# Grouped-query attention with rotary embedding, then a top-two mixture of experts

A Trainium2 kernel in Tile, and a series of changes to it. Each change is traced through the code, then its result is given.

The attention half runs as a list of timed steps that `manual_schedule` issues in sorted order: normalise, project, rotate, transpose queries and keys on TensorE, take row maxima, exponentiate on ScalarE and multiply by the values. Queries and keys are held as a rounded F32R part and a remainder, laid side by side so that one matmul sums their products. The router then picks two experts for each token, and GpSimd scatters one record per choice into per-expert regions of `slots`; `block_table` derives the blocks of 256 records after the first `NSEL` from the counts in `cum`. Blocks below `NFULL` are computed whole, later blocks compute tile 0 under `If(in_use > b)`, and their second tiles run only under `If(large > b)`. Each block gathers rows by indirect DMA, runs gate, up and down matmuls, and adds into `sums`; Tile derives the waits from the order in which the tiles are written and read.

## The inputs

The reference program's inputs, by name, type and shape:

~~~text
L0_attn_x: float32 [8, 256, 256]
L0_attn_Wq: float32 [256, 256]
L0_attn_Wk: float32 [256, 64]
L0_attn_Wv: float32 [256, 64]
L0_attn_Wo: float32 [256, 256]
L0_attn_b_out: float32 [256]
L0_ffn_w_router: float32 [8, 256]
L0_ffn_wg: float32 [8, 640, 256]
L0_ffn_wu: float32 [8, 640, 256]
L0_ffn_wd: float32 [8, 256, 640]
L0_ffn_sg: float32 [2, 640, 256]
L0_ffn_su: float32 [2, 640, 256]
L0_ffn_sd: float32 [2, 256, 640]
~~~

## The kernel

This version passes the check below.

~~~python
from contextlib import ExitStack
import concourse.bass as bass
import concourse.tile as tile
from concourse import mybir
from concourse.bass import ts
from concourse.masks import make_identity
from concourse._compat import with_exitstack
F32 = mybir.dt.float32
F32R = mybir.dt.float32r
BF16 = mybir.dt.bfloat16
I32 = mybir.dt.int32
AF = mybir.ActivationFunctionType
ALU = mybir.AluOpType
AX = mybir.AxisListType
PSUM = bass.MemoryType.PSUM
P = 128
EPS = 1e-5
NEG = -1e30
HD = 8
HB = 32
RB = 64
KS = HB + 2
KR = KS + 2
EB = 256
@with_exitstack
def attn_moe_kernel(
    ctx: ExitStack,
    tc: tile.TileContext,
    x: bass.AP,
    wq: bass.AP,
    wk: bass.AP,
    wv: bass.AP,
    wo: bass.AP,
    b_out: bass.AP,
    wr: bass.AP,
    shared: bass.AP,
    routed: bass.AP,
    rope: bass.AP,
    out: bass.AP,
):
    nc = tc.nc
    B, T, D = x.shape
    KC = D // P
    TT = T // P
    NT = B * TT
    NH = D // HD
    NSEL = routed.shape[0] // P
    WR = routed.shape[1]
    I = WR // 3 // KC
    IC = I // P
    WS = shared.shape[1]
    IS = WS // 3 // KC
    ISC = IS // P
    G = 4
    NKV = NH // G
    NK = NKV * HD
    NC = NKV // G
    J = P // RB
    NS = NKV // J
    QSCALE = HD**-0.5
    FT = 4
    NTOK = NT * P
    ET = EB // P
    RW = 4
    NBLK = (2 * NTOK - NSEL) // EB + NSEL
    NFULL = 2 * NTOK // EB
    const = ctx.enter_context(tc.tile_pool(name="const", bufs=1))
    keep = ctx.enter_context(tc.tile_pool(name="keep", bufs=1))
    dram = ctx.enter_context(
        tc.tile_pool(name="dram", bufs=1, space=bass.MemoryType.DRAM)
    )
    small = ctx.enter_context(tc.tile_pool(name="small", bufs=4))
    shared_pool = ctx.enter_context(tc.tile_pool(name="shared", bufs=1))
    ps_mm = ctx.enter_context(tc.tile_pool(name="ps_mm", bufs=5, space=PSUM))
    ps_tp = ctx.enter_context(tc.tile_pool(name="ps_tp", bufs=2, space=PSUM))
    ps_av = ctx.enter_context(tc.tile_pool(name="ps_av", bufs=1, space=PSUM))
    early = ExitStack()
    aconst = early.enter_context(tc.tile_pool(name="aconst", bufs=1))
    work = early.enter_context(tc.tile_pool(name="work", bufs=2))
    xs = keep.tile([P, NT, D], F32, name="xs")
    records = keep.tile([P, NT, 2, RW], I32, name="records")
    rows = dram.tile([NTOK, D], F32, name="rows")
    NSLOT = NSEL * NTOK + (NBLK - NSEL) * EB
    NREG = -(-NSLOT // (16 * EB)) * 16
    slots = dram.tile([NREG * EB, RW], I32, name="slots")
    sums = dram.tile([NTOK + EB, D], F32, name="sums")
    ident = const.tile([P, P], F32, name="ident")
    make_identity(nc, ident)
    def load_x(b):
        nc.sync.dma_start(
            out=xs[:, ts(b, TT), :], in_=x[b].rearrange("(t p) d -> p t d", p=P)
        )
    load_x(0)
    wqkv = aconst.tile([P, KC, D + 2 * NK], F32, name="wqkv")
    for w, lo, n in ((wq, 0, D), (wk, D, NK), (wv, D + NK, NK)):
        nc.scalar.dma_start(
            out=wqkv[:, :, lo : lo + n], in_=w.rearrange("(k p) n -> p k n", p=P)
        )
    ropes = aconst.tile([P, 2, TT, HD], F32, name="ropes")
    nc.scalar.dma_start(out=ropes, in_=rope)
    for b in range(1, B):
        load_x(b)
    wo_sb = aconst.tile([P, KC, D], F32, name="wo_sb")
    nc.scalar.dma_start(out=wo_sb, in_=wo.rearrange("(k p) n -> p k n", p=P))
    bias = aconst.tile([P, D], F32, name="bias")
    nc.scalar.dma_start(out=bias, in_=b_out.partition_broadcast(P))
    wr_sb = const.tile([P, KC, NSEL], F32, name="wr_sb")
    nc.scalar.dma_start(out=wr_sb, in_=wr)
    mask = aconst.tile([P, P], BF16, name="mask")
    nc.gpsimd.memset(mask, 0.0)
    nc.gpsimd.affine_select(
        out=mask,
        in_=mask,
        pattern=[[-1, P]],
        compare_op=ALU.is_ge,
        fill=NEG,
        base=0,
        channel_multiplier=1,
    )
    ident_b = aconst.tile([P, P], BF16, name="ident_b")
    nc.vector.tensor_copy(ident_b, ident)
    ident_r = aconst.tile([P, P], F32R, name="ident_r")
    nc.vector.tensor_copy(ident_r, ident)
    NQ = NH // 2 * HB
    qs_of = [aconst.tile([P, NS // 2, NQ + HB], F32R, name=f"qs_{i}") for i in range(TT)]
    ks_of = [aconst.tile([P, NS, J, RB], F32R, name=f"ks_{i}") for i in range(TT)]
    qAs, ksts = (
        [aconst.tile([P, n, T], F32R, name=f"{name}_{i}") for i in range(3)]
        for name, n in (("qA", NS * G), ("kst", NS))
    )
    v_aug = {}
    def clear_operands(i):
        ks, qs = ks_of[i].bitcast(F32), qs_of[i].bitcast(F32)
        nc.gpsimd.memset(ks[:, :, :, HB:], 0.0)
        nc.gpsimd.memset(ks[:, :, :, KS:KR], 1.0)
        nc.gpsimd.memset(qs[:, :, NQ:], 0.0)
    def clear_values(i):
        for tt in range(TT):
            t = v_aug[i * TT + tt] = aconst.tile([P, NKV, 32], F32, name=f"v_aug{i}_{tt}")
            nc.gpsimd.memset(t, 0.0)
            nc.gpsimd.memset(t[:, :, HD : HD + 1], 1.0)
    half = const.tile([P, FT], F32, name="half")
    nc.gpsimd.memset(half, -0.5)
    ws_sb = const.tile([P, WS], F32, name="ws_sb")
    def set_up_router():
        nonlocal order, ones, before, upto, region0, fills, blocks, cum, unused
        order = const.tile([P, NSEL], F32, name="order")
        for e in range(NSEL):
            nc.gpsimd.memset(order[:, e : e + 1], float(NSEL - e))
        ones = const.tile([P, P], BF16, name="ones")
        before = const.tile([P, P], BF16, name="before")
        nc.gpsimd.memset(ones, 1.0)
        nc.gpsimd.affine_select(
            out=before,
            in_=ones,
            pattern=[[1, P]],
            compare_op=ALU.is_gt,
            fill=0.0,
            base=0,
            channel_multiplier=-1,
        )
        upto = const.tile([P, 2 * NSEL, 2 * NSEL], F32, name="upto")
        nc.gpsimd.memset(upto, 1.0)
        nc.gpsimd.affine_select(
            out=upto,
            in_=upto,
            pattern=[[1, 2 * NSEL], [-1, 2 * NSEL]],
            compare_op=ALU.is_ge,
            fill=0.0,
            base=0,
            channel_multiplier=0,
        )
        def counter(name, *pattern, base=0):
            sizes = [n for _, n in pattern]
            i = const.tile([P, *sizes], I32, name=f"{name}_i")
            nc.gpsimd.iota(i, pattern=[*map(list, pattern)], base=base, channel_multiplier=0)
            f = const.tile([P, *sizes], F32, name=name)
            nc.vector.tensor_copy(f, i)
            return f
        region0 = counter("region0", (NTOK, NSEL))
        fills = counter("fills", (-P, 2), (EB, NTOK // EB - 1), base=EB + P)
        blocks = counter("blocks", (1, NBLK - NSEL))
        cum = const.tile([P, NT + 1, NSEL], BF16, name="cum")
        nc.vector.memset(cum[:, 0, :], 0.0)
        unused = aconst.tile([NREG, EB, RW], I32, name="unused")
        nc.gpsimd.memset(unused, 0)
        nc.gpsimd.iota(
            unused[:, :, 1], pattern=[[1, EB]], base=NTOK, channel_multiplier=0
        )
        nc.gpsimd.memset(records, 0)
        nc.gpsimd.iota(
            records[:, :, :, 0], pattern=[[P, NT], [0, 2]], base=0, channel_multiplier=1
        )
        nc.gpsimd.iota(
            records[:, :, :, 1], pattern=[[1, NT], [0, 2]], base=0, channel_multiplier=NT
        )
    order = ones = before = upto = region0 = fills = blocks = cum = unused = None
    def moments(mv, i, src):
        st = small.tile([P, 6], F32, tag="st", name="st")
        nc.vector.bn_stats(st, src)
        nc.vector.bn_aggr(mv[:, i, :], st)
    def rstd(mv, n):
        r = small.tile([P, n], F32, tag=f"rstd{n}", name="r")
        nc.gpsimd.tensor_scalar(r, mv[:, :, 1], EPS, None, ALU.add)
        nc.gpsimd.tensor_tensor(r, r, half[:, 0:n], ALU.pow)
        return r
    def normed(dst, src, mv, r, i):
        nc.vector.tensor_scalar(
            dst, src, mv[:, i, 0:1], r[:, i : i + 1], ALU.subtract, ALU.mult
        )
    timeline = []
    def at(when, step, *args):
        timeline.append((when, len(timeline), step, args))
    held = {}
    def clear_slots():
        nc.scalar.dma_start(out=slots.rearrange("(p r) c -> p r c", r=EB), in_=unused)
    PIECES = 8
    def load_shared(i):
        some = ts(i, WS // PIECES)
        nc.scalar.dma_start(out=ws_sb[:, some], in_=shared[:, some])
    def norm1(b):
        mv = small.tile([P, TT, 2], F32, tag="mv1", name=f"mv1_{b}", bufs=2)
        for tt in range(TT):
            moments(mv, tt, xs[:, b * TT + tt, :])
        held["mv1", b] = mv, rstd(mv, TT)
    def normed1(b):
        mv, r = held.pop(("mv1", b))
        for tt in range(TT):
            xn = work.tile([P, D], F32, tag="xn", name=f"xn{b}_{tt}")
            normed(xn, xs[:, b * TT + tt, :], mv, r, tt)
            held["xn", b, tt] = xn
    def transposed(b, tt):
        xn = held.pop(("xn", b, tt))
        pt = ps_tp.tile([P, KC, P], F32, tag="tp", name=f"pxn{b}_{tt}")
        for k in range(KC):
            nc.tensor.transpose(pt[:, k, :], xn[:, ts(k, P)], ident)
        xnT = work.tile([P, KC, P], F32, tag="xnT", name=f"xnT{b}_{tt}")
        nc.scalar.copy(xnT, pt)
        held["xnT", b, tt] = xnT
    def copier(b):
        return nc.scalar.copy if b < 2 else nc.vector.tensor_copy
    NHK = (D + NK) // HD
    H2 = HD // 2
    def project(b, tt):
        xnT = held.pop(("xnT", b, tt))
        pq = ps_tp.tile([P, D + 2 * NK], F32, tag="tp", name=f"pq{b}_{tt}")
        for k in range(KC):
            nc.tensor.matmul(
                pq,
                lhsT=xnT[:, k, :],
                rhs=wqkv[:, k, :],
                start=(k == 0),
                stop=(k == KC - 1),
            )
        nc.scalar.copy(
            v_aug[b % 3 * TT + tt][:, :, 0:HD],
            pq[:, D + NK :].rearrange("p (h d) -> p h d", d=HD),
        )
        heads = pq[:, 0 : D + NK].rearrange("p (h d) -> p h d", d=HD)
        ra = work.tile([P, NHK, HD], F32, tag="ra", name=f"ra{b}_{tt}", bufs=1)
        rb = work.tile([P, NHK, HD], F32, tag="rb", name=f"rb{b}_{tt}", bufs=1)
        cos, sin = ropes[:, 0, tt, :], ropes[:, 1, tt, :]
        nc.vector.tensor_tensor(
            ra, heads, cos.unsqueeze(1).to_broadcast([P, NHK, HD]), ALU.mult
        )
        for to, of in ((0, H2), (H2, 0)):
            nc.vector.tensor_tensor(
                rb[:, :, to : to + H2],
                heads[:, :, of : of + H2],
                sin[:, to : to + H2].unsqueeze(1).to_broadcast([P, NHK, H2]),
                ALU.mult,
            )
        full = work.tile([P, NHK, HD], F32, tag="full", name=f"full{b}_{tt}")
        engine = nc.vector if b == 0 and tt > 0 else nc.gpsimd
        engine.tensor_tensor(full, ra, rb, ALU.add)
        held["qs", b, tt] = full
    def split(b, tt, i):
        full = held["qs", b, tt]
        if i == 0:
            to = ks_of[tt][:, :, :, 0:HB].rearrange(
                "p c j (b a d) -> p (c j) b a d", b=2, a=2, d=HD
            )
            of = full[:, NH:, :].unsqueeze(2).to_broadcast([P, NKV, 2, HD])
            pairs = [(to[:, :, :, 0, :], to[:, :, :, 1, :], of)]
        else:
            c, b2 = divmod(i - 1, 2)
            to = qs_of[tt][:, c // 2, 0:NQ].rearrange(
                "p (g j e a b d) -> p e j g a b d", g=G, j=J, e=2, a=2, b=2
            )[:, c % 2]
            of = full[:, ts(c, J * G), :].rearrange("p (j g) d -> p j g d", g=G)
            pairs = [(to[:, :, :, 0, b2, :], to[:, :, :, 1, b2, :], of)]
        engine = nc.vector if b == 0 and tt > 0 else nc.gpsimd
        for low, high, of in pairs:
            engine.tensor_copy(high, of)
            engine.tensor_tensor(low, of, high, ALU.subtract)
    def keysT(b, tt):
        ks = ks_of[tt]
        pt = ps_tp.tile([P, NS, P], F32, tag="tp", name=f"pkT{b}_{tt}")
        for c in range(NS):
            nc.tensor.matmul(
                pt[:, c, :],
                lhsT=ks[:, c].rearrange("p j r -> p (j r)"),
                rhs=ident_r,
                start=True,
                stop=True,
            )
        copier(b - 1)(ksts[b % 3][:, :, ts(tt, P)], pt)
    def queriesT(b, tt, c):
        qs = qs_of[tt]
        pt = ps_tp.tile([P, G, P], F32, tag="tp", name=f"pqT{b}_{tt}_{c}")
        for g in range(G):
            lo = (2 * J * g + c % 2) * HB
            nc.tensor.matmul(
                pt[:, g, :],
                lhsT=qs[:, c // 2, lo : lo + P],
                rhs=ident_r,
                start=True,
                stop=True,
            )
        nc.scalar.copy(qAs[b % 3][:, ts(c, G), ts(tt, P)], pt)
    def half_of(j, rows):
        return slice(j * RB, j * RB + rows)
    def maxima_of(tt):
        ng = 512 // ((tt + 1) * P)
        return [(c, g0, ng) for c in range(NS) for g0 in range(0, G, ng)]
    def maxima(b, tt, c, g0, ng):
        qA, kst = qAs[b % 3], ksts[b % 3]
        if ("nmx", b, tt) not in held:
            held["nmx", b, tt] = small.tile(
                [P, J, NS, G], F32, tag="nmx", name=f"nmx{b}_{tt}", bufs=2
            )
        nmx = held["nmx", b, tt]
        width = (tt + 1) * P
        sc = [ps_mm.tile([P, ng, width], F32, tag="mm", name="sc") for j in range(J)]
        for g in range(ng):
            for j in range(J):
                nc.tensor.matmul(
                    sc[j][:, g, :],
                    lhsT=qA[half_of(j, KS), c * G + g0 + g, ts(tt, P)],
                    rhs=kst[half_of(j, KS), c, 0:width],
                    start=(g == 0),
                    stop=False,
                )
        for j in range(J):
            nc.tensor.matmul(
                sc[j][:, :, width - P :],
                lhsT=ident_b,
                rhs=mask.unsqueeze(1).to_broadcast([P, ng, P]),
                start=False,
                stop=True,
            )
            nc.vector.tensor_reduce(
                nmx[:, j, c, g0 : g0 + ng], sc[j], AX.X, ALU.max, negate=True
            )
    def split_shift(b, tt):
        nmx = held.pop(("nmx", b, tt))
        nhl = small.tile([P, J, 2, NS * G], F32R, tag="nhl", name=f"nhl{b}_{tt}", bufs=2)
        nmx = nmx.rearrange("p j c g -> p j (c g)")
        nc.vector.tensor_copy(nhl[:, :, 1, :], nmx)
        nc.vector.tensor_tensor(nhl[:, :, 0, :], nmx, nhl[:, :, 1, :], ALU.subtract)
        held["nhl", b, tt] = nhl
    def shiftT(b, tt):
        nhl = held.pop(("nhl", b, tt))
        pm = ps_tp.tile([2 * NH, P], F32, tag="tp", name=f"pm{b}_{tt}")
        nc.tensor.matmul(
            pm,
            lhsT=nhl.rearrange("p j a n -> p (j a n)"),
            rhs=ident_r,
            start=True,
            stop=True,
        )
        nm = work.tile([2 * NH, P], F32R, tag="nm", name=f"nm{b}_{tt}")
        nc.vector.tensor_copy(nm, pm)
        for j in range(J):
            nc.sync.dma_start(
                out=qAs[b % 3][j * RB + KS : j * RB + KR, :, ts(tt, P)].bitcast(F32),
                in_=nm[ts(j, 2 * NS * G), :].bitcast(F32),
            )
    def weights_of(b, c, s, t):
        sc = [ps_mm.tile([P, G, P], F32, tag="mm", name="scT") for j in range(J)]
        for j in range(J):
            nc.tensor.matmul(
                sc[j],
                lhsT=ksts[b % 3][half_of(j, KR), c, ts(s, P)],
                rhs=qAs[b % 3][half_of(j, KR), ts(c, G), ts(t, P)],
                start=True,
                stop=True,
            )
        for j in range(J):
            e = work.tile([P, G, P], F32, tag="ex", name="ex", bufs=EX)
            nc.scalar.activation(e, sc[j], AF.Exp, scale=QSCALE)
            if s == t:
                nc.gpsimd.affine_select(
                    out=e,
                    in_=e,
                    pattern=[[0, G], [1, P]],
                    compare_op=ALU.is_ge,
                    fill=0.0,
                    base=0,
                    channel_multiplier=-1,
                )
            held["ex", b, c * J + j, s, t] = e
    def values(b, c, s, t):
        if s == 0:
            held["av", b, c, t] = ps_av.tile([P, 512], F32, tag="av", name=f"av{b}_{c}_{t}")
        av = held["av", b, c, t]
        for j in range(G):
            e = held.pop(("ex", b, c * G + j, s, t))
            nc.tensor.matmul(
                av[32 * j : 32 * j + 32, :],
                lhsT=v_aug[b % 3 * TT + s][:, c * G + j, :],
                rhs=e.rearrange("p g t -> p (g t)"),
                start=(s == 0),
                stop=(s == t),
            )
        if s == t:
            avs = work.tile([P, 512], F32, tag="avs", name="avs")
            copier(b)(avs, held.pop(("av", b, c, t)))
            held["avs", b, c, t] = avs
    def softmaxed(b, c, t):
        avs = held.pop(("avs", b, c, t))
        if c == 0:
            held["cx", b, t] = work.tile([P, D], F32, tag="cx", name=f"cx{b}_{t}", bufs=4)
        cx = held["cx", b, t]
        pt = ps_tp.tile([P, G, G, 32], F32, tag="tp", name="pav")
        for g in range(G):
            nc.tensor.transpose(
                pt[:, g, :, :].rearrange("p j r -> p (j r)"), avs[:, ts(g, P)], ident
            )
        rs = small.tile([P, G, G], F32, tag="rs", name="rs")
        nc.vector.reciprocal(
            rs, pt[:, :, :, HD : HD + 1].rearrange("p g j x -> p g (j x)")
        )
        nc.vector.tensor_tensor(
            cx[:, ts(c, P)].rearrange("p (j g d) -> p g j d", j=G, g=G),
            pt[:, :, :, 0:HD],
            rs.unsqueeze(3).to_broadcast([P, G, G, HD]),
            ALU.mult,
        )
    def contextT(b, t):
        cx = held.pop(("cx", b, t))
        pt = ps_tp.tile([P, KC, P], F32, tag="tp", name=f"pcx{b}_{t}")
        for k in range(KC):
            nc.tensor.transpose(pt[:, k, :], cx[:, ts(k, P)], ident)
        cxT = work.tile([P, KC, P], F32, tag="cxT", name=f"cxT{b}_{t}")
        nc.scalar.copy(cxT, pt)
        held["cxT", b, t] = cxT
    def projected(b, t):
        cxT = held.pop(("cxT", b, t))
        py = ps_tp.tile([P, D], F32, tag="tp", name=f"py{b}_{t}")
        for k in range(KC):
            nc.tensor.matmul(
                py,
                lhsT=cxT[:, k, :],
                rhs=wo_sb[:, k, :],
                start=(k == 0),
                stop=(k == KC - 1),
            )
        if t == 0:
            held["y", b] = (
                work.tile([P, TT, D], F32, tag="y", name=f"y{b}", bufs=1),
                small.tile([P, TT, 2], F32, tag="mvy", name=f"mvy{b}", bufs=2),
            )
        y, mvy = held["y", b]
        nc.vector.tensor_tensor(y[:, t, :], py, bias, ALU.add)
        moments(mvy, t, y[:, t, :])
    def norm_y(g):
        held["mvy", g] = rstd(held["y", g][1], TT)
    def normed_y(g):
        (y, mvy), r = held["y", g], held.pop(("mvy", g))
        for i in range(TT):
            normed(y[:, i, :], y[:, i, :], mvy, r, i)
    def residual(g, i):
        y, n = held["y", g][0], g * TT + i
        nc.gpsimd.tensor_tensor(xs[:, n, :], xs[:, n, :], y[:, i, :], ALU.add)
    def norm2(g):
        del held["y", g]
        mv2 = small.tile([P, TT, 2], F32, tag="mv2", name=f"mv2_{g}", bufs=2)
        for i in range(TT):
            moments(mv2, i, xs[:, g * TT + i, :])
        held["mv2", g] = mv2, rstd(mv2, TT)
    def normed2(g):
        mv2, r = held.pop(("mv2", g))
        xn = shared_pool.tile([P, TT, D], F32, tag="x2n", name=f"x2n{g}")
        for i in range(TT):
            normed(xn[:, i, :], xs[:, g * TT + i, :], mv2, r, i)
        held["x2n", g] = xn
        nc.sync.dma_start(
            out=rows[g * T : (g + 1) * T, :].rearrange("(t p) d -> p t d", p=P), in_=xn
        )
    def tokensT(g, i):
        if i == 0:
            held["x2T", g] = shared_pool.tile(
                [P, KC, T], F32, tag="x2T", name=f"x2T{g}", bufs=3
            )
        pt = ps_tp.tile([P, KC, P], F32, tag="tp", name=f"px2{g}_{i}")
        for k in range(KC):
            nc.tensor.transpose(pt[:, k, :], held["x2n", g][:, i, ts(k, P)], ident)
        nc.scalar.copy(held["x2T", g][:, :, ts(i, P)], pt)
    def sel(name, n=NSEL):
        return small.tile([P, TT, n] if n else [P, TT], F32, tag=name, name=name, bufs=2)
    def wide(a):
        return a.unsqueeze(2).to_broadcast([P, TT, NSEL])
    def logits(g):
        pl = ps_tp.tile([P, TT, NSEL], F32, tag="tp", name=f"pl{g}")
        for i in range(TT):
            for k in range(KC):
                nc.tensor.matmul(
                    pl[:, i, :],
                    lhsT=held["x2T", g][:, k, ts(i, P)],
                    rhs=wr_sb[:, k, :],
                    start=(k == 0),
                    stop=(k == KC - 1),
                )
        s = sel("s")
        nc.scalar.activation(s, pl, AF.Exp, scale=-1.0)
        held["s", g] = s
    def best(s, k):
        m, eq, pr, hot = sel(f"m{k}", 0), sel("eq"), sel("pr", 0), sel(f"hot{k}")
        nc.vector.tensor_reduce(m, s, AX.X, ALU.max)
        nc.vector.tensor_tensor(eq, s, wide(m), ALU.is_equal)
        nc.vector.tensor_tensor(
            eq, eq, order.unsqueeze(1).to_broadcast([P, TT, NSEL]), ALU.mult
        )
        nc.vector.tensor_reduce(pr, eq, AX.X, ALU.max)
        nc.vector.tensor_tensor(hot, eq, wide(pr), ALU.is_equal)
        return m, hot
    def first_choice(g):
        s = held["s", g]
        nc.vector.tensor_scalar_add(s, s, 1.0)
        nc.vector.reciprocal(s, s)
        m1, hot1 = best(s, 1)
        nc.vector.scalar_tensor_tensor(s, hot1, -2.0, s, ALU.mult, ALU.add)
        held["best", g] = m1, hot1
    def second_choice(g):
        m1, hot1 = held.pop(("best", g))
        m2, hot2 = best(held.pop(("s", g)), 2)
        chosen = small.tile([P, TT, NSEL], BF16, tag="chosen", name="chosen", bufs=2)
        nc.vector.tensor_tensor(chosen, hot1, hot2, ALU.add)
        for i in range(TT):
            n = g * TT + i
            nc.vector.tensor_tensor(
                cum[:, n + 1, :], cum[:, n, :], chosen[:, i, :], ALU.add
            )
        held["hot", g] = hot1, hot2, chosen
        held["best", g] = m1, m2
    def shares(g):
        m1, m2 = held.pop(("best", g))
        den = sel("den", 0)
        nc.vector.tensor_tensor(den, m1, m2, ALU.add)
        nc.vector.reciprocal(den, den)
        held["weight", g] = m1, m2, den
    def places(g):
        hot1, hot2, chosen = held.pop(("hot", g))
        place = ps_tp.tile([P, TT, NSEL], F32, tag="tp", name=f"place{g}")
        for i in range(TT):
            n = g * TT + i
            nc.tensor.matmul(
                place[:, i, :], lhsT=before, rhs=chosen[:, i, :], start=True, stop=False
            )
            nc.tensor.matmul(
                place[:, i, :], lhsT=ones, rhs=cum[:, n, :], start=False, stop=True
            )
        row = sel("row")
        nc.vector.tensor_tensor(
            row, place, region0.unsqueeze(1).to_broadcast([P, TT, NSEL]), ALU.add
        )
        for k, hot in enumerate((hot1, hot2)):
            to_row = sel("to_row")
            nc.vector.tensor_tensor(to_row, hot, row, ALU.mult)
            to = small.tile([P, TT], I32, tag=f"to{k}", name=f"to{k}", bufs=2)
            row_of = sel("row_of", 0)
            nc.vector.tensor_reduce(row_of, to_row, AX.X, ALU.add)
            nc.vector.tensor_copy(to, row_of)
            held["to", g, k] = to
    def scatter(g, i):
        n = g * TT + i
        for k in range(2):
            record = records[:, n, k, :]
            *best_two, den = held["weight", g]
            nc.gpsimd.tensor_tensor(
                record[:, 2:3].bitcast(F32),
                best_two[k][:, i : i + 1],
                den[:, i : i + 1],
                ALU.mult,
            )
            put = nc.gpsimd.indirect_dma_start(
                out=slots,
                out_offset=bass.IndirectOffsetOnAxis(
                    ap=held["to", g, k][:, i : i + 1], axis=0
                ),
                in_=record,
                in_offset=None,
            )
            tc.declare_no_dep(put.ins, group="slots", reason="slots differ")
            tc.add_to_no_dep_group("slots", put.ins)
    def parts(w, ic):
        n = ic * P * KC
        gate, up = (
            w[:, lo : lo + n].rearrange("p (k i) -> p k i", k=KC) for lo in (0, n)
        )
        return gate, up, w[:, 2 * n :].rearrange("p (i d) -> p i d", d=D)
    def gate_up(w, ic, i, xT):
        gate, up, _ = parts(w, ic)
        gu = ps_mm.tile([P, 2, xT.shape[2]], F32, tag="mm", name="gu")
        for half, m in enumerate((gate, up)):
            for k in range(KC):
                nc.tensor.matmul(
                    gu[:, half, :],
                    lhsT=m[:, k, ts(i, P)],
                    rhs=xT[:, k, :],
                    start=(k == 0),
                    stop=(k == KC - 1),
                )
        return gu
    def down(w, ic, act, t):
        po = ps_mm.tile([P, D], F32, tag="mm", name="po")
        d = parts(w, ic)[2]
        for k in range(ic):
            nc.tensor.matmul(
                po,
                lhsT=act[:, k, ts(t, P)],
                rhs=d[:, k, :],
                start=(k == 0),
                stop=(k == ic - 1),
            )
        return po
    def shared_gate_up(b, i):
        if i == 0:
            held["act", b] = shared_pool.tile([P, ISC, T], F32, tag="sact", name=f"sact{b}")
        x2T = held["x2T", b]
        gu = gate_up(ws_sb, ISC, i, x2T)
        if b == B - 1:
            sg = shared_pool.tile([P, T], F32, tag="th", name="sg", bufs=2)
            nc.scalar.activation(sg, gu[:, 0, :], AF.Silu)
            nc.vector.tensor_tensor(held["act", b][:, i, :], sg, gu[:, 1, :], ALU.mult)
            return
        th = shared_pool.tile([P, T], F32, tag="th", name="th", bufs=2)
        nc.scalar.activation(th, gu[:, 0, :], AF.Tanh, scale=0.5)
        nc.vector.scalar_tensor_tensor(th, th, 1.0, gu[:, 0, :], ALU.add, ALU.mult)
        nc.vector.scalar_tensor_tensor(
            held["act", b][:, i, :], th, 0.5, gu[:, 1, :], ALU.mult, ALU.mult
        )
    def shared_down(b, t):
        po = down(ws_sb, ISC, held["act", b], t)
        n = b * TT + t
        if b == B - 1:
            nc.vector.tensor_tensor(acc[:, n, :], po, acc[:, n, :], ALU.add)
            return
        ya = shared_pool.tile([P, D], F32, tag="ya", name=f"ya{b}_{t}", bufs=2)
        nc.vector.tensor_copy(ya, po)
        nc.sync.dma_start(out=of_tiles(n, 1), in_=ya.unsqueeze(1))
    def of_tiles(n, count):
        return sums[0:NTOK, :].rearrange("(p n) d -> p n d", n=NT)[:, n : n + count, :]
    def clear_sums():
        zero = shared_pool.tile([P, D], F32, tag="ya", name="zero", bufs=2)
        nc.gpsimd.memset(zero, 0.0)
        zeros = zero.unsqueeze(1).to_broadcast([P, TT, D])
        nc.scalar.dma_start(out=of_tiles((B - 1) * TT, TT), in_=zeros)
        rest = sums[NTOK : NTOK + EB, :].rearrange("(p n) d -> p n d", p=P)
        nc.scalar.dma_start(out=rest, in_=zeros[:, 0:ET, :])
    def block_table():
        pc = ps_tp.tile([P, NSEL], F32, tag="tp", name="pc")
        nc.tensor.matmul(pc, lhsT=ones, rhs=cum[:, NT, :], start=True, stop=True)
        FB = NTOK // EB - 1
        shape = [P, 2, NSEL, FB]
        more = tables.tile(shape, F32, name="more")
        nc.vector.tensor_tensor(
            more,
            pc.unsqueeze(1).unsqueeze(3).to_broadcast(shape),
            fills.unsqueeze(2).to_broadcast(shape),
            ALU.is_gt,
        )
        kinds = 2 * NSEL
        nb = const.tile([P, kinds], F32, name="nb")
        nc.vector.tensor_reduce(
            nb.rearrange("p (a e) -> p a e", a=2), more, AX.X, ALU.add
        )
        large = nb[:, 0:NSEL]
        nc.vector.tensor_tensor(nb[:, NSEL:], nb[:, NSEL:], large, ALU.subtract)
        nbs = nb.unsqueeze(1).to_broadcast([P, kinds, kinds])
        run = tables.tile([P, kinds, kinds], F32, name="run")
        nc.vector.tensor_tensor(run, upto, nbs, ALU.mult)
        end = const.tile([P, kinds], F32, name="end")
        nc.vector.tensor_reduce(end, run, AX.X, ALU.add)
        lag = const.tile([P, kinds], F32, name="lag")
        nc.vector.tensor_copy(lag, nb)
        for lo, op in ((NSEL - 1, ALU.subtract), (NSEL, ALU.add)):
            some = lag[:, lo : kinds - 1]
            nc.vector.tensor_tensor(some, some, nb[:, 0 : kinds - 1 - lo], op)
        final = const.tile([P, 1], F32, name="final")
        nc.vector.tensor_scalar_add(final, end[:, kinds - 1 :], -1.0)
        block = const.tile([P, NBLK - NSEL], F32, name="block")
        nc.vector.tensor_scalar(block, blocks, final, None, ALU.min)
        shape = [P, NBLK - NSEL, kinds]
        def by_expert(a):
            return a.unsqueeze(1).to_broadcast(shape)
        def by_block(a):
            return a.unsqueeze(2).to_broadcast(shape)
        def summed(name, a):
            t = const.tile([P, NBLK - NSEL], F32, name=name)
            nc.vector.tensor_reduce(t, a, AX.X, ALU.add)
            return t
        past = tables.tile(shape, F32, name="past")
        nc.vector.tensor_tensor(past, by_expert(end), by_block(block), ALU.is_le)
        expert = summed("expert", past)
        over = const.tile([P, NBLK - NSEL], F32, name="over")
        nc.vector.tensor_scalar(
            over, expert, float(NSEL) - 0.5, float(-NSEL), ALU.is_gt, ALU.mult
        )
        nc.vector.tensor_tensor(expert, expert, over, ALU.add)
        which = const.tile([P, NBLK - NSEL], I32, name="which")
        nc.vector.tensor_copy(which, expert)
        nc.vector.tensor_tensor(past, past, by_expert(lag), ALU.mult)
        start = summed("start", past)
        nc.vector.tensor_tensor(start, block, start, ALU.subtract)
        nc.vector.tensor_scalar(start, start, 1.0, float(EB), ALU.add, ALU.mult)
        first = const.tile([P, NBLK - NSEL], I32, name="first")
        nc.vector.scalar_tensor_tensor(
            start, expert, float(NTOK), start, ALU.mult, ALU.add
        )
        empty = const.tile([P, NBLK - NSEL], F32, name="empty")
        nc.vector.tensor_scalar(
            empty, blocks, float(EB), float(NSEL * NTOK), ALU.mult, ALU.add
        )
        nc.vector.tensor_tensor(empty, empty, start, ALU.subtract)
        nc.vector.tensor_scalar(block, blocks, final, None, ALU.is_gt)
        nc.vector.tensor_tensor(empty, empty, block, ALU.mult)
        nc.vector.tensor_tensor(first, start, empty, ALU.add)
        used = const.tile([P, 2], I32, name="used")
        for i in range(2):
            n = (i + 1) * NSEL
            nc.vector.tensor_scalar_add(used[:, i : i + 1], end[:, n - 1 : n], float(NSEL))
        return which, first, used
    def gathered(dst, src, idx):
        nc.gpsimd.indirect_dma_start(
            out=dst,
            out_offset=None,
            in_=src,
            in_offset=bass.IndirectOffsetOnAxis(ap=idx, axis=0),
        )
    def number(engine, a, b, most):
        return engine.value_load(a[0:1, b : b + 1], min_val=0, max_val=most)
    def fetch_weights(b):
        w = held["w", b] = wpool.tile([P, WR], F32, tag="w", name=f"w{b}")
        if b < NSEL:
            nc.sync.dma_start(out=w, in_=routed[ts(b, P), :])
            return
        e = number(nc.sync, which, b - NSEL, NSEL - 1)
        nc.sync.dma_start(
            out=w.unsqueeze(1),
            in_=routed.rearrange("(e p) w -> p e w", p=P)[:, bass.ds(e, 1), :],
        )
    def fetch_records(b):
        held["of", b] = ffn.tile([P, ET, RW], I32, tag="of", name=f"of{b}", bufs=12)
        if b < NSEL:
            of = slots[b * NTOK : b * NTOK + EB, :]
        else:
            s = number(nc.sync, first, b - NSEL, NSLOT - EB)
            of = slots[bass.ds(s, EB), :]
        order = "(p t) c -> p t c" if b < NFULL else "(t p) c -> p t c"
        nc.sync.dma_start(out=held["of", b], in_=of.rearrange(order, t=ET))
    def fetch_rows(b, tiles):
        for t in tiles:
            xg = ffn.tile([P, D], F32, tag="xg", name=f"xg{b}_{t}", bufs=6 * ET)
            held.setdefault(("xg", b), []).append(xg)
            gathered(xg, rows, held["of", b][:, t, 0:1])
    def turned(xg, b):
        n = len(xg) * P
        pt = ps_tp.tile([P, KC, n], F32, tag="tp", name=f"pxg{b}")
        for t, rows_of in enumerate(xg):
            for k in range(KC):
                nc.tensor.transpose(pt[:, k, ts(t, P)], rows_of[:, ts(k, P)], ident)
        xgT = ffn.tile([P, KC, n], F32, tag=f"xgT{n}", name=f"xgT{b}")
        nc.scalar.copy(xgT, pt)
        return xgT
    def block_gate_up(w, xgT, b):
        n = xgT.shape[2]
        act = ffn.tile([P, IC, n], F32, tag=f"act{n}", name=f"act{b}")
        for i in range(IC):
            gu = gate_up(w, IC, i, xgT)
            sg = ffn.tile([P, n], F32, tag=f"sg{n}", name="sg", bufs=3)
            nc.scalar.activation(sg, gu[:, 0, :], AF.Silu)
            nc.vector.tensor_tensor(act[:, i, :], sg, gu[:, 1, :], ALU.mult)
        return act
    def block_down(w, b, act, of, tiles):
        for i, t in enumerate(tiles):
            po = down(w, IC, act, i)
            y = ffn.tile([P, D], F32, tag="yb", name=f"yb{b}_{t}", bufs=4)
            nc.vector.tensor_scalar(y, po, of[:, t, 2:3].bitcast(F32), None, ALU.mult)
            put = nc.gpsimd.indirect_dma_start(
                out=sums,
                out_offset=bass.IndirectOffsetOnAxis(ap=of[:, t, 1:2], axis=0),
                in_=y,
                in_offset=None,
                compute_op=ALU.add,
            )
            tc.declare_no_dep(put.ins, group=f"sums{b}", reason="rows differ")
            tc.add_to_no_dep_group(f"sums{b}", put.ins)
    def fetch_sums(g):
        nc.sync.dma_start(out=acc[:, ts(g, FT), :], in_=of_tiles(g * FT, FT))
    def span(g, tiles):
        return slice(g * FT + tiles[0], g * FT + tiles[-1] + 1)
    def third_norm(g, tiles):
        n = len(tiles)
        mv3 = small.tile([P, n, 2], F32, tag="mv3", name=f"mv3_{g}", bufs=2)
        for i, j in enumerate(tiles):
            moments(mv3, i, acc[:, g * FT + j, :])
        r = rstd(mv3, n)
        held["norm", g, tiles[0]] = mv3, r
    def scaled(g, tiles):
        mv3, r = held.pop(("norm", g, tiles[0]))
        n = len(tiles)
        mr = small.tile([P, n], F32, tag="mr", name="mr", bufs=2)
        nc.vector.scalar_tensor_tensor(mr, mv3[:, :, 0], -1.0, r, ALU.mult, ALU.mult)
        for i, j in enumerate(tiles):
            a = acc[:, g * FT + j, :]
            nc.scalar.activation(
                a, a, AF.Identity, scale=r[:, i : i + 1], bias=mr[:, i : i + 1]
            )
    def with_residual(g, tiles):
        n = span(g, tiles)
        nc.vector.tensor_tensor(acc[:, n, :], acc[:, n, :], xs[:, n, :], ALU.add)
        nc.sync.dma_start(
            out=out.rearrange("b (t p) d -> p (b t) d", p=P)[:, n, :], in_=acc[:, n, :]
        )
    EX = 9
    at(0.6, clear_slots)
    at(0.7, clear_sums)
    for i in range(PIECES):
        at(-0.3 + 0.19 * i, load_shared, i)
    for i in range(TT):
        at(-2.2, clear_operands, i)
    for i in range(3):
        at((-1.97, -0.96, 0.02)[i], clear_values, i)
    at(0.5, set_up_router)
    at(-2.3, norm1, 0)
    at(-2.3, normed1, 0)
    for tt in range(TT):
        at(-2, transposed, 0, tt)
        at(-1.9, project, 0, tt)
        at(-1.85, split, 0, tt, 0)
        at(-1.84, keysT, 0, tt)
        for c in range(NS):
            at(-1.84 + 0.04 * (c // 2), split, 0, tt, 2 * c + 1)
            at(-1.84 + 0.04 * (c // 2), split, 0, tt, 2 * c + 2)
            at(-1.82 + 0.04 * (c // 2), queriesT, 0, tt, c)
    for b in range(B):
        if b > 0:
            at(b - 2.08, norm1, b)
            at(b - 2.035, normed1, b)
            for tt in range(TT):
                a = b - 1.95 + 0.45 * tt
                at(a, transposed, b, tt)
                at(a + 0.05, project, b, tt)
                for i in range(1 + 2 * NS):
                    at(a + 0.09 + 0.024 * i, split, b, tt, i)
                at(a + 0.22, keysT, b, tt)
                for c in range(NS):
                    at(a + 0.28 + 0.045 * c, queriesT, b, tt, c)
        when = b - 0.98
        for tt in range(TT):
            for m in maxima_of(tt):
                at(when, maxima, b, tt, *m)
                when += 0.07
            at(when + 0.001, split_shift, b, tt)
            at(when + 0.07, shiftT, b, tt)
        last = b == B - 1
        parts_of = [(c, t) for c in range(NC) for t in range(TT)]
        when, unit = b, 0.98 / (NC * 3 * G)
        if b == 0:
            parts_of.sort(key=lambda part: part[1])
            when, unit = -0.4, 0.04
        for c, t in parts_of:
            if b == 0 and t > 0:
                when = max(when, 0)
            for s in range(t + 1):
                for j in range(0, G, J):
                    at(when, weights_of, b, (c * G + j) // J, s, t)
                    when += J * unit
                at(when + 0.05, values, b, c, s, t)
            a = when + (0.1 if last else 0.12)
            at(a, softmaxed, b, c, t)
            if c == NC - 1:
                at(a + 0.05, contextT, b, t)
                at(a + 0.09, projected, b, t)
        a = b + (1.175 if last else 1.24)
        at(a if last else a - 0.04, norm_y, b)
        at(a, normed_y, b)
        for t in range(TT):
            at(a + 0.02 + 0.01 * t, residual, b, t)
        at(a + 0.07, norm2, b)
        at(a + (0.07 if last else 0.125), normed2, b)
        if last:
            for t in range(TT):
                at(a + 0.145 + 0.015 * t, tokensT, b, t)
            at(a + 0.175, logits, b)
            at(a + 0.1751, first_choice, b)
            at(a + 0.1752, second_choice, b)
            at(a + 0.225, places, b)
            at(a + 0.2251, shares, b)
            for t in range(TT):
                at(a + 0.226, scatter, b, t)
            continue
        for t in range(TT):
            at(a + 0.19 + 0.02 * t, tokensT, b, t)
        at(a + 0.24, logits, b)
        at(a + 0.27, first_choice, b)
        at(a + 0.302, second_choice, b)
        at(a + 0.37, places, b)
        at(a + 0.375, shares, b)
        for t in range(TT):
            at(a + 0.39 + 0.03 * t, scatter, b, t)
    spans = {b: (b + 1.5, b + 2.5) for b in range(B - 4)}
    spans[B - 4] = B - 2.5, B - 1.4
    spans[B - 3] = B - 1.4, B - 0.08
    for b, (a, z) in spans.items():
        step = (z - a) / (ISC + 2 * TT)
        for i in range(ISC):
            at(a + step * i, shared_gate_up, b, i)
        for t in range(TT):
            at(a + step * (ISC + 2 * t), shared_down, b, t)
    for i in range(ISC):
        a = 0.04 + 0.036 * i if i < ISC - 3 else 0.36 if i < ISC - 1 else 0.43
        at(B + a, shared_gate_up, B - 2, i)
    for t in range(TT):
        at(B + 0.43, shared_down, B - 2, t)
    def free_early():
        nonlocal acc, wpool, ffn, tables
        early.close()
        tables = ctx.enter_context(
            tc.tile_pool(name="tables", bufs=1, reuse_waits="tile")
        )
        late = ctx.enter_context(tc.tile_pool(name="late", bufs=1))
        acc = late.tile([P, NT, D], F32, name="acc")
        wpool = ctx.enter_context(tc.tile_pool(name="wpool", bufs=3, reuse_waits="tile"))
        ffn = ctx.enter_context(tc.tile_pool(name="ffn", bufs=2))
    def make_table():
        nonlocal which, first, used
        which, first, used = block_table()
    acc = wpool = ffn = tables = which = first = used = None
    AHEAD = 2
    at(B + 0.26, free_early)
    at(B + 0.27, fetch_weights, 0)
    at(B + 0.28, fetch_weights, 1)
    for b in range(2):
        at(B + 0.41, fetch_records, b)
        at(B + 0.411, fetch_rows, b, range(ET))
    at(B + 0.42, make_table)
    at(B + 0.45, fetch_records, 2)
    PRE = 6
    for i in range(PRE):
        at(B + 0.9, shared_gate_up, B - 1, i)
    with tc.manual_schedule():
        for _, _, step, args in sorted(timeline, key=lambda e: e[:2]):
            step(*args)
    some = range(NFULL, NBLK)
    xgT = turned(held.pop(("xg", 0)), 0)
    pending = None
    for b in range(NFULL):
        fetch_weights(b + AHEAD)
        if b + AHEAD + 1 < NFULL:
            fetch_records(b + AHEAD + 1)
        elif b + AHEAD + 1 == NFULL:
            for n in some:
                fetch_records(n)
        if b + AHEAD < NFULL:
            fetch_rows(b + AHEAD, range(ET))
        elif b + AHEAD == NFULL:
            for n in some:
                fetch_rows(n, [0])
        w = held.pop(("w", b))
        act = block_gate_up(w, xgT, b)
        xgT = turned(held.pop(("xg", b + 1)), b + 1)
        if pending is not None:
            block_down(*pending)
        pending = w, b, act, held.pop(("of", b)), range(ET)
    block_down(*pending)
    large, in_use = (
        nc.values_load(used[0:1, i : i + 1], min_val=0, max_val=NBLK) for i in range(2)
    )
    for b in some:
        if b + AHEAD < NBLK:
            fetch_weights(b + AHEAD)
        w, of, now = held.pop(("w", b)), held.pop(("of", b)), xgT
        if b + 1 < NBLK:
            xgT = turned(held.pop(("xg", b + 1)), b + 1)
        with tc.If(in_use > b):
            block_down(w, b, block_gate_up(w, now, b), of, [0])
    with tc.If(large > NFULL):
        for b in some:
            with tc.If(large > b):
                fetch_weights(b)
                fetch_records(b)
                fetch_rows(b, range(1, ET))
                w, of, xg = (held.pop((name, b)) for name in ("w", "of", "xg"))
                act = block_gate_up(w, turned(xg, b), b)
                block_down(w, b, act, of, range(1, ET))
    NF = NT // FT
    full, most, rest = (range(n, z) for n, z in ((0, FT), (0, FT - TT), (FT - TT, FT)))
    final = NF - 1
    behind = {
        PRE: [(fetch_sums, g) for g in (final, *range(final))],
        ISC - 2: [(third_norm, 0, full)],
        ISC - 1: [(third_norm, 1, full), (scaled, 0, full), (third_norm, final, most)],
        ISC: [
            (with_residual, 0, full),
            (scaled, 1, full),
            (third_norm, 2, full),
            (with_residual, 1, full),
            (scaled, final, most),
            (with_residual, final, most),
        ],
        ISC + 1: [
            (third_norm, final, rest),
            (scaled, 2, full),
            (scaled, final, rest),
            (with_residual, 2, full),
            (with_residual, final, rest),
        ],
    }
    with tc.manual_schedule():
        for i in range(PRE, ISC + TT):
            if i < ISC:
                shared_gate_up(B - 1, i)
            else:
                shared_down(B - 1, i - ISC)
            for step, *args in behind.get(i, ()):
                step(*args)
def _rope_constants(np, T, dim, theta=10000.0):
    f = np.float32
    inv = (f(1.0) / np.power(f(theta), np.arange(0, dim, 2, dtype=f) / f(dim))).astype(f)
    freqs = np.outer(np.arange(T, dtype=f), inv).astype(f)
    cos, sin = np.cos(freqs), np.sin(freqs)
    both = np.stack([np.concatenate([cos, cos], 1), np.concatenate([-sin, sin], 1)])
    return np.ascontiguousarray(
        both.reshape(2, T // 128, 128, dim).transpose(2, 0, 1, 3).astype(f)
    )
def kernel(**inputs):
    import numpy as np
    import concourse.bacc as bacc
    from concourse.bass_utils import run_bass_kernel_spmd as run
    def given(name):
        return np.asarray(inputs["L0_" + name])
    def rows_inner(w):
        u, o, i = w.shape
        return np.ascontiguousarray(w.reshape(u, o, i // 128, 128).transpose(0, 3, 2, 1))
    x = given("attn_x")
    D = x.shape[2]
    arrays = {"x": x}
    for name in ("Wq", "Wk", "Wv", "Wo", "b_out"):
        arrays[name] = given("attn_" + name)
    arrays["w_router"] = rows_inner(given("ffn_w_router")[None])[0]
    def laid_out(w):
        return rows_inner(w).transpose(1, 0, 2, 3).reshape(128, w.shape[0], -1)
    sg, su, sd = (given("ffn_" + name) for name in ("sg", "su", "sd"))
    one = [w.reshape(1, -1, D) for w in (sg, su)] + [sd.transpose(1, 0, 2).reshape(1, D, -1)]
    arrays["shared"] = np.concatenate([laid_out(w)[:, 0] for w in one], 1)
    three = [laid_out(given("ffn_" + name)) for name in ("wg", "wu", "wd")]
    arrays["routed"] = np.concatenate(three, 2).transpose(1, 0, 2).reshape(-1, three[0].shape[2] * 3)
    arrays["rope"] = _rope_constants(np, x.shape[1], HD)
    nc = bacc.Bacc("TRN2", target_bir_lowering=False, num_devices=1)
    fed, args = {}, []
    for name, a in arrays.items():
        a = np.ascontiguousarray(a)
        fed[f"in_{name}"] = a
        args.append(
            nc.dram_tensor(
                f"in_{name}", a.shape, mybir.dt.from_np(a.dtype), kind="ExternalInput"
            ).ap()
        )
    args.append(nc.dram_tensor("out_0", x.shape, F32, kind="ExternalOutput").ap())
    with tile.TileContext(nc) as tc:
        attn_moe_kernel(tc, *args)
    return run(nc, [fed], core_ids=[0]).results[0]["out_0"]
~~~

## The check

Each version is built for the chip and then run in the instruction-level simulator with its race detector on. The run must end, and the outputs must be finite and agree with the reference within bounds. A version can fail by a data race (a PSUM bank conflict among them), a semaphore race, a deadlock, NaN or inf, wrong values, a read of memory that it has not written, or a refusal by the build. The simulator fills memory that was never written with NaN and refuses most reads of bytes that still belong to an earlier tile. Tile gives a tile its slot at its first write; tiles of one tag take their slots in the order in which the code first writes them, while other ready work may be reordered; a deadlock over slots is found when the kernel is built.

## Change 1, to the kernel above

~~~diff
--- before.py
+++ after.py
@@ -64,6 +64,7 @@
     RW = 4
     NBLK = (2 * NTOK - NSEL) // EB + NSEL
     NFULL = 2 * NTOK // EB
+    NLIKELY = NBLK - 2
     const = ctx.enter_context(tc.tile_pool(name="const", bufs=1))
     keep = ctx.enter_context(tc.tile_pool(name="keep", bufs=1))
     dram = ctx.enter_context(
@@ -121,8 +122,8 @@
     nc.vector.tensor_copy(ident_b, ident)
     ident_r = aconst.tile([P, P], F32R, name="ident_r")
     nc.vector.tensor_copy(ident_r, ident)
-    NQ = NH // 2 * HB
-    qs_of = [aconst.tile([P, NS // 2, NQ + HB], F32R, name=f"qs_{i}") for i in range(TT)]
+    NQ = NH * HB
+    qs_of = [aconst.tile([P, NQ + RB - HB], F32R, name=f"qs_{i}") for i in range(TT)]
     ks_of = [aconst.tile([P, NS, J, RB], F32R, name=f"ks_{i}") for i in range(TT)]
     qAs, ksts = (
         [aconst.tile([P, n, T], F32R, name=f"{name}_{i}") for i in range(3)]
@@ -133,7 +134,7 @@
         ks, qs = ks_of[i].bitcast(F32), qs_of[i].bitcast(F32)
         nc.gpsimd.memset(ks[:, :, :, HB:], 0.0)
         nc.gpsimd.memset(ks[:, :, :, KS:KR], 1.0)
-        nc.gpsimd.memset(qs[:, :, NQ:], 0.0)
+        nc.vector.memset(qs[:, NQ:], 0.0)
     def clear_values(i):
         for tt in range(TT):
             t = v_aug[i * TT + tt] = aconst.tile([P, NKV, 32], F32, name=f"v_aug{i}_{tt}")
@@ -284,9 +285,9 @@
             pairs = [(to[:, :, :, 0, :], to[:, :, :, 1, :], of)]
         else:
             c, b2 = divmod(i - 1, 2)
-            to = qs_of[tt][:, c // 2, 0:NQ].rearrange(
-                "p (g j e a b d) -> p e j g a b d", g=G, j=J, e=2, a=2, b=2
-            )[:, c % 2]
+            to = qs_of[tt][:, 0:NQ].rearrange(
+                "p (q g j e a b d) -> p q e j g a b d", g=G, j=J, e=2, a=2, b=2, d=HD
+            )[:, c // 2, c % 2]
             of = full[:, ts(c, J * G), :].rearrange("p (j g) d -> p j g d", g=G)
             pairs = [(to[:, :, :, 0, b2, :], to[:, :, :, 1, b2, :], of)]
         engine = nc.vector if b == 0 and tt > 0 else nc.gpsimd
@@ -309,10 +310,10 @@
         qs = qs_of[tt]
         pt = ps_tp.tile([P, G, P], F32, tag="tp", name=f"pqT{b}_{tt}_{c}")
         for g in range(G):
-            lo = (2 * J * g + c % 2) * HB
+            lo = ((c // 2 * G + g) * 2 * J + c % 2) * HB
             nc.tensor.matmul(
                 pt[:, g, :],
-                lhsT=qs[:, c // 2, lo : lo + P],
+                lhsT=qs[:, lo : lo + P],
                 rhs=ident_r,
                 start=True,
                 stop=True,
@@ -727,10 +728,16 @@
         nc.vector.tensor_scalar(block, blocks, final, None, ALU.is_gt)
         nc.vector.tensor_tensor(empty, empty, block, ALU.mult)
         nc.vector.tensor_tensor(first, start, empty, ALU.add)
-        used = const.tile([P, 2], I32, name="used")
+        used = const.tile([P, 3], I32, name="used")
         for i in range(2):
             n = (i + 1) * NSEL
             nc.vector.tensor_scalar_add(used[:, i : i + 1], end[:, n - 1 : n], float(NSEL))
+        seldom = const.tile([P, 2], F32, name="seldom")
+        for i, (n, most) in enumerate(((NSEL, NFULL), (kinds, NLIKELY))):
+            nc.vector.tensor_scalar(
+                seldom[:, i : i + 1], end[:, n - 1 : n], float(most - NSEL), None, ALU.is_gt
+            )
+        nc.vector.tensor_tensor(used[:, 2:3], seldom[:, 0:1], seldom[:, 1:2], ALU.max)
         return which, first, used
     def gathered(dst, src, idx):
         nc.gpsimd.indirect_dma_start(
@@ -842,9 +849,9 @@
         at(-1.85, split, 0, tt, 0)
         at(-1.84, keysT, 0, tt)
         for c in range(NS):
-            at(-1.84 + 0.04 * (c // 2), split, 0, tt, 2 * c + 1)
-            at(-1.84 + 0.04 * (c // 2), split, 0, tt, 2 * c + 2)
-            at(-1.82 + 0.04 * (c // 2), queriesT, 0, tt, c)
+            at(-1.84 + 0.02 * c, split, 0, tt, 2 * c + 1)
+            at(-1.84 + 0.02 * c, split, 0, tt, 2 * c + 2)
+            at(-1.83 + 0.02 * c, queriesT, 0, tt, c)
     for b in range(B):
         if b > 0:
             at(b - 2.08, norm1, b)
~~~

The change packs the query operand of each `qs_of` tile into one flat row with a single cleared tail, staggers batch 0's `split` and `queriesT` steps by `c`, and adds a flag column to `used`. Two things are to be checked: whether every column in a `queriesT` slice `qs[:, lo : lo + P]` is written before that read, and whether `split` places each head where `lo` expects it.

With `HB` = 32, `J` = 2 and `G` = 4, `lo` for c = 0 is 128g, so `qs[:, lo : lo + P]` takes four 32-column blocks (j, e): (0,0), (0,1), (1,0), (1,1). The two `split` steps of c = 0 fill only e = 0, columns 128g to 128g+31 and 128g+64 to 128g+95. The e = 1 blocks belong to c = 1, and `nc.vector.memset(qs[:, NQ:], 0.0)` covers only the tail. In batch 0, `queriesT` for c = 0 stands at -1.83 and the splits of c = 1 at -1.82. The first matmul on the fresh `qs_0` therefore reads 64 of its 128 columns before any write; the later split is ordered behind that read.

`split` puts a head at block ((q·4+g)·2+j)·2+e. That is where `lo` starts for j = 0, and j = 1 lies 64 columns on, so placement agrees. Where `NS` exceeds 2, c = 1 with g = 3 also reads columns 512 to 543 at -1.81, which c = 2 writes at -1.80; the read at -1.83 comes first.

Verdict: it reads memory that it has not written, or goes out of bounds.

Result: the version read memory that it had not written, or went out of bounds.

~~~text
RuntimeError: Attempt to read data for sbuf tensor qs_0_123 (id: 17) accessed memory that's partially uninitialized
~~~

## Change 2, to the kernel above

~~~diff
--- before.py
+++ after.py
@@ -64,6 +64,7 @@
     RW = 4
     NBLK = (2 * NTOK - NSEL) // EB + NSEL
     NFULL = 2 * NTOK // EB
+    NLIKELY = NBLK - 2
     const = ctx.enter_context(tc.tile_pool(name="const", bufs=1))
     keep = ctx.enter_context(tc.tile_pool(name="keep", bufs=1))
     dram = ctx.enter_context(
@@ -727,10 +728,16 @@
         nc.vector.tensor_scalar(block, blocks, final, None, ALU.is_gt)
         nc.vector.tensor_tensor(empty, empty, block, ALU.mult)
         nc.vector.tensor_tensor(first, start, empty, ALU.add)
-        used = const.tile([P, 2], I32, name="used")
+        used = const.tile([P, 3], I32, name="used")
         for i in range(2):
             n = (i + 1) * NSEL
             nc.vector.tensor_scalar_add(used[:, i : i + 1], end[:, n - 1 : n], float(NSEL))
+        seldom = const.tile([P, 2], F32, name="seldom")
+        for i, (n, most) in enumerate(((NSEL, NFULL), (kinds, NLIKELY))):
+            nc.vector.tensor_scalar(
+                seldom[:, i : i + 1], end[:, n - 1 : n], float(most - NSEL), None, ALU.is_gt
+            )
+        nc.vector.tensor_tensor(used[:, 2:3], seldom[:, 0:1], seldom[:, 1:2], ALU.max)
         return which, first, used
     def gathered(dst, src, idx):
         nc.gpsimd.indirect_dma_start(
@@ -954,7 +961,7 @@
     with tc.manual_schedule():
         for _, _, step, args in sorted(timeline, key=lambda e: e[:2]):
             step(*args)
-    some = range(NFULL, NBLK)
+    some = range(NFULL, NLIKELY)
     xgT = turned(held.pop(("xg", 0)), 0)
     pending = None
     for b in range(NFULL):
@@ -976,26 +983,29 @@
             block_down(*pending)
         pending = w, b, act, held.pop(("of", b)), range(ET)
     block_down(*pending)
-    large, in_use = (
-        nc.values_load(used[0:1, i : i + 1], min_val=0, max_val=NBLK) for i in range(2)
+    large, in_use, more = (
+        nc.values_load(used[0:1, i : i + 1], min_val=0, max_val=NBLK) for i in range(3)
     )
-    for b in some:
-        if b + AHEAD < NBLK:
+    for b in range(NFULL, NLIKELY):
+        if b + AHEAD < NLIKELY:
             fetch_weights(b + AHEAD)
         w, of, now = held.pop(("w", b)), held.pop(("of", b)), xgT
-        if b + 1 < NBLK:
+        if b + 1 < NLIKELY:
             xgT = turned(held.pop(("xg", b + 1)), b + 1)
         with tc.If(in_use > b):
             block_down(w, b, block_gate_up(w, now, b), of, [0])
-    with tc.If(large > NFULL):
-        for b in some:
-            with tc.If(large > b):
-                fetch_weights(b)
-                fetch_records(b)
-                fetch_rows(b, range(1, ET))
-                w, of, xg = (held.pop((name, b)) for name in ("w", "of", "xg"))
-                act = block_gate_up(w, turned(xg, b), b)
-                block_down(w, b, act, of, range(1, ET))
+    with tc.If(more > 0):
+        for b in range(NFULL, NBLK):
+            for t in range(ET):
+                if b < NLIKELY and t == 0:
+                    continue
+                with tc.If((large if t else in_use) > b):
+                    fetch_weights(b)
+                    fetch_records(b)
+                    fetch_rows(b, [t])
+                    w, of, xg = (held.pop((name, b)) for name in ("w", "of", "xg"))
+                    act = block_gate_up(w, turned(xg, b), b)
+                    block_down(w, b, act, of, [t])
     NF = NT // FT
     full, most, rest = (range(n, z) for n, z in ((0, FT), (0, FT - TT), (FT - TT, FT)))
     final = NF - 1
~~~

The change ends the prefetched tail loop at `NLIKELY` and moves the remaining blocks, one tile at a time, under an `If` on a new flag in `used[:, 2:3]`. Two things are to be checked: whether `more` is positive whenever any block or second tile is left for that branch, and whether each `held` entry popped there holds exactly the tile `t` that `block_down` then uses.

`end` is a running count with the large kinds first, so `large` is `end` at `NSEL - 1` plus `NSEL`, and `in_use` is `end` at `kinds - 1` plus `NSEL`. Column 0 of `seldom` tests the first count against `NFULL - NSEL`, which is large > NFULL. Column 1 tests the second against `NLIKELY - NSEL`, which is in_use > NLIKELY. Their maximum is 1 when either holds. The branch runs t = 1 for b ≥ NFULL under large > b, which implies the first test, and t = 0 for b ≥ NLIKELY under in_use > b, which implies the second. Tile 0 of lower blocks, passed by `continue`, is computed in the tail loop.

`some` ends at `NLIKELY`, and the main and tail loops pop every `xg` list made from it. `fetch_rows(b, [t])` therefore starts an empty list, and the pop empties it before the next t. `block_down` takes activation index 0 and `of[:, t, ...]`; the order `"(t p) c -> p t c"` makes tile t the records from 128t on.

Verdict: it passes the check.

Result: the version passed the check.

## Change 3, on top of change 2

~~~diff
--- before.py
+++ after.py
@@ -961,7 +961,7 @@
     with tc.manual_schedule():
         for _, _, step, args in sorted(timeline, key=lambda e: e[:2]):
             step(*args)
-    some = range(NFULL, NLIKELY)
+    some = range(NFULL, NBLK)
     xgT = turned(held.pop(("xg", 0)), 0)
     pending = None
     for b in range(NFULL):
~~~

The change widens `some` to `range(NFULL, NBLK)`, so records and first-tile rows are prefetched for the last two blocks as well, while the tail loop still ends at `NLIKELY`. Two things are to be checked: whether the `xg` list popped in the `more` branch puts the rows of tile `t` at the index `block_down` uses, and whether the `of` and `xg` slots suffice for the added tiles.

`some` is read only by the two prefetch loops, so blocks `NLIKELY` and `NLIKELY + 1` now enter the `more` branch with `("xg", b)` holding tile 0. At t = 0 `fetch_rows(b, [0])` uses `setdefault(...).append`, so the list becomes two copies of tile 0, gathered by the same records. `turned` makes 256 columns, and `block_down(w, b, act, of, [0])` uses activation index 0, the first copy, with `of[:, 0, ...]`. It scatters once, so nothing is added twice. The pop removes the list; at t = 1 the new list is just tile 1, again at index 0.

Tags `of` and `xg` have 12 slots each, since `ET` is 2 in `bufs=6 * ET`. The prefetch opens the same tiles as the first printed kernel, which passes the check. The prefetched `of` tiles of the last two blocks are last read by their own gathers. Their two `xg` tiles stay until the branch; the tail loop gathers none, so 10 `xg` slots remain. Each branch step adds one tile and reads it in its own `turned`.

Verdict: it passes the check.

Result: the version passed the check.
